# A change to a kernel

A Trainium2 kernel in Tile. Each change is traced through the code before it is run; then its result is given, and at the end why.

## The inputs

The reference program's inputs, by name, type and shape:

~~~text
x: float32 [8, 128, 36, 36]
L0_conv_c0: float32 [1, 128, 1, 1]
L0_conv_w_x: float32 [128, 128, 1, 1]
L0_conv_b_x: float32 [128]
L0_conv_w_qx: float32 [128, 128, 3, 3]
L0_conv_w_qc: float32 [128, 128, 3, 3]
L0_conv_w_kx: float32 [128, 128, 3, 3]
L0_conv_w_kc: float32 [128, 128, 3, 3]
L0_conv_w_vx: float32 [128, 128, 3, 3]
L0_conv_w_vc: float32 [128, 128, 3, 3]
L0_conv_w_z: float32 [128, 256, 1, 1]
L0_conv_b_z: float32 [128]
L0_conv_w_n: float32 [128, 256, 1, 1]
L0_conv_b_n: float32 [128]
L0_conv_w_h: float32 [128, 384, 1, 1]
L0_conv_b_h: float32 [128]
L0_conv_w_o: float32 [128, 128, 1, 1]
L0_conv_b_o: float32 [128]
L1_attn_mask: bool [4, 512]
L1_attn_Wq: float32 [128, 128]
L1_attn_bq: float32 [128]
L1_attn_Wk: float32 [128, 128]
L1_attn_bk: float32 [128]
L1_attn_w: float32 [128]
L1_attn_bw: float32 [1]
L1_ffn_gate_w: float32 [64, 128]
L1_ffn_gate_b: float32 [64]
L1_ffn_weight1: float32 [64, 129, 512]
L1_ffn_weight2: float32 [64, 513, 128]
~~~

## The kernel

This version passes the check below. Parts that the changes do not touch are left out, as marked.

~~~python
from collections import deque
from contextlib import ExitStack
from itertools import chain
import concourse.bass as bass
import concourse.tile as tile
from concourse import mybir
from concourse.masks import make_identity
from concourse._compat import with_exitstack
F32 = mybir.dt.float32
AF = mybir.ActivationFunctionType
ALU = mybir.AluOpType
AX = mybir.AxisListType
NB, C, H, W = 8, 128, 36, 36
N = H * W
HV, WV = H - 2, W - 2
HW = W // 2
D = HV * WV
CH = 432
NCH = N // CH
RC = H // NCH
T = 108
NT = N // T
TPC = CH // T
KT = [(j, min(128, N - j)) for j in range(0, N, 128)]
NKT = len(KT)
REM = KT[-1][1]
DT = 116
DTILES = [(o, min(DT, D - o)) for o in range(0, D, DT)]
NDT = len(DTILES)
KROWS = [(0, 12), (12, 11), (23, 11)]
G = 32
E, HID, O = 64, 512, 128
NHC = HID // 128
EG = 4
NGR = E // EG
NF = 8
FIVES = 4 * 5 * (NF // 2)
SLOTS = []
for m in range(NF // 2):
    for i in range(2):
        half = (m + i) % 2
        SLOTS.append((m, [slice(64 * half + 32 * h, 64 * half + 32 * h + 32) for h in range(2)]))
    SLOTS.append((NF // 2 + m, [slice(64 * h, 64 * h + 64) for h in range(2)]))
NP = len(SLOTS)
IN_TURN = [m + i for m in range(NF // 2) for i in (0, NF // 2)]
LAG = 3
SHIFT = 6.5
DVE_PAIRS = (2, 5, 8, 11)
PACE = 400
HALVES = [slice(0, 64), slice(64, 128)]
REM_BANKS = [[(q + i, rows) for i in range(2) for rows in HALVES] for q in (0, 2)]
REM_BANKS.append([(NF // 2 + i, slice(0, 128)) for i in range(4)])
REM_SLOTS = [REM_BANKS[:2], REM_BANKS[2:]]
@with_exitstack
def kernel_body(
    ctx: ExitStack,
    tc: tile.TileContext,
    x: bass.AP,
    c0: bass.AP,
    w_x: bass.AP,
    b_x: bass.AP,
    w_q: bass.AP,
    w_k: bass.AP,
    w_v: bass.AP,
# ... lines 65 to 82 left out
):
    nc = tc.nc
    mm = nc.tensor.matmul
    ctx.enter_context(tc.manual_schedule())
    const = ctx.enter_context(tc.tile_pool(name="const", bufs=1))
    small = ctx.enter_context(tc.tile_pool(name="small", bufs=3))
    dram = ctx.enter_context(
        tc.tile_pool(name="dram", bufs=1, space=bass.MemoryType.DRAM)
    )
    def loaded(ap, name, pool=const, tag=None):
        t = pool.tile(list(ap.shape), F32, tag=tag or name, name=name)
        nc.sync.dma_start(t, ap)
        return t
    kd = [dram.tile([NKT, 128, NF * 128], F32, tag=f"kd{b % 2}", name=f"kd{b}") for b in range(NB)]
    tokd = [dram.tile([N, C], F32, tag=f"tokd{b % 2}", name=f"tokd{b}") for b in range(NB)]
    t2d = [dram.tile([C, N], F32, tag=f"t2d{b}", name=f"t2d{b}") for b in range(NB)]
    gd = [dram.tile([E, N], F32, tag=f"gd{b}", name=f"gd{b}") for b in range(NB)]
    pooled_s = const.tile([128, E * NB + 32 - NB], F32, tag="pooled", name="pooled")
    nc.gpsimd.memset(pooled_s[:, E * NB :], 0.0)
    pooled = pooled_s[:, : E * NB].rearrange("p (e b) -> p e b", b=NB)
    ident = const.tile([128, 128], F32, tag="ident", name="ident")
    make_identity(nc, ident)
    eod = dram.tile([NB, E, O], F32, tag="eod", name="eod")
    with ExitStack() as loop, ExitStack() as score:
        def pool(name, bufs, stack=loop, side="left", space=bass.MemoryType.SB):
            return stack.enter_context(
                tc.tile_pool(name=name, bufs=bufs, side=side, space=space)
            )
# ... lines 111 to 116 left out
        kstp = pool("kstp", 3, score, "right")
        qfp = pool("qfp", NF + 1, score, "right")
        lp = pool("lp", 3, score, "right")
        rpp = pool("rpp", 3, score, "right")
        acc = pool("acc", 2, score, "right")
        ps_d = pool("ps_d", 2, score, "right", bass.MemoryType.PSUM)
        ps_n = pool("ps_n", 4, space=bass.MemoryType.PSUM)
        def big_tile(name):
            return big.tile([128, NT * 128], F32, tag="big", name=name)
        def chunk_tile(name):
            return chunks.tile([128, CH], F32, tag="chunk", name=name)
        def aux(name):
            return ps_n.tile([128, 512], F32, tag="n", name=name)
        xs = {}
        def load_x(b):
            xs[b] = big_tile(f"x{b}")
            nc.sync.dma_start(xs[b][:, :N], x[b])
        raw_taps, turned_taps = {}, {}
        def load_raw_taps(w, name):
            h = big_tile(name)[:, : 12 * C].rearrange("p (y j c) -> p y j c", y=3, j=4)
            g = w.rearrange("i (y x) o -> i y x o", x=3)
            g1 = chunk_tile("g1")[:, : 3 * C].rearrange("p (y c) -> p y c", y=3)
            nc.sync.dma_start(h[:, :, 0, :], g[:, :, 0, :])
            nc.sync.dma_start(h[:, :, 3, :], g[:, :, 2, :])
            nc.sync.dma_start(g1, g[:, :, 1, :])
            raw_taps[name] = (h, g1)
# ... lines 143 to 157 left out
        bw_s = const.tile([128, 1], F32, tag="bw", name="bw_s")
# ... lines 159 to 161 left out
        neg_half = const.tile([128, NT], F32, tag="neg_half", name="neg_half")
        nc.gpsimd.memset(neg_half, -0.5)
        ones = const.tile([128, 128], F32, tag="ones", name="ones")
        nc.gpsimd.memset(ones, 1.0)
        gavg = const.tile([C, C], F32, tag="gavg", name="gavg")
        gavg3 = gavg.rearrange("p (g r) -> p g r", r=C // G)
        nc.gpsimd.memset(gavg, G / C)
        nc.gpsimd.affine_select(
            out=gavg3, in_=gavg3, compare_op=ALU.is_ge, fill=0.0, base=0,
            pattern=[[-(C // G), G], [0, C // G]], channel_multiplier=1,
        )
        nc.gpsimd.affine_select(
            out=gavg3, in_=gavg3, compare_op=ALU.is_ge, fill=0.0, base=C // G - 1,
            pattern=[[C // G, G], [0, C // G]], channel_multiplier=-1,
        )
        pairs = const.tile([128, 2, 2], F32, tag="pairs", name="pairs")
        nc.gpsimd.memset(pairs, 0.0)
        for s in range(2):
            nc.gpsimd.memset(pairs[64 * s : 64 * s + 64, 1, s : s + 1], 1.0)
            for o in (32 * s, 64 + 32 * s):
                nc.gpsimd.memset(pairs[o : o + 32, 0, s : s + 1], 1.0)
        by_key = const.tile([128, 2, REM], F32, tag="by_key", name="by_key")
        for s in range(2):
            nc.vector.tensor_reduce(
                by_key[:, s, :], ident.rearrange("p (b m) -> p m b", m=REM), AX.X, ALU.add
            )
        xpad = one.tile([C, H + 2, W + 2], F32, tag="xpad", name="xpad")
        nc.gpsimd.memset(xpad, 0.0)
        xwin = one.tile([C, 4, (H + 2) * HW], F32, tag="xwin", name="xwin")
        for r in (0, H + 1):
            nc.gpsimd.memset(xwin[:, :, r * HW : (r + 1) * HW], 0.0)
        hb = const.tile([C, 1], F32, tag="hb", name="hb")
        def context():
# ... lines 195 to 198 left out
            for t in range(9):
                mm(pv[:, :1], wvc_s[:, t * C : (t + 1) * C], c0_s, start=(t == 0), stop=(t == 8))
            yield
            vc = small.tile([C, 1], F32, tag="vc", name="vc")
            nc.vector.tensor_copy(vc, pv[:, :1])
            yield
            ph = aux("ph")
            mm(ph[:, :1], wh_s[:, 2, :], vc, start=True, stop=True)
            yield
            nc.vector.tensor_add(hb, ph[:, :1], bh_s)
        LNEXP = "natural_log_exp_and_others"
        nc.scalar.preload_act_table_set(LNEXP)
        def plus_eps(var, eps, shape):
            ve = small.tile(shape, F32, tag="ve", name="ve")
            nc.vector.tensor_scalar(ve, var, eps, None, ALU.add)
            return ve
        def rsqrt(dst, ve):
            p, f = dst.shape
            nc.gpsimd.tensor_tensor(dst, ve, neg_half[:p, :f], ALU.pow)
        TAKE = (False, 1)
        def step(rest=1):
            return (False, rest)
        def matmuls(rest=0):
            return (True, rest)
        behind = [0]
        def bmm(out, lhsT, rhs, **kw):
            behind[0] += max(out.free_size(), 128) + 20
            mm(out, lhsT, rhs, **kw)
        def turned_to(out, in_, identity):
            behind[0] += 148
            nc.tensor.transpose(out, in_, identity)
        def conv_turns(taps, rows, y0, dst, inner):
            r0, nr = rows
            even, odd = ((1, slice(1, WV, 2)), (0, slice(0, WV, 2))) if inner else (
                (0, slice(0, W, 2)), (0, slice(1, W, 2)))
            for j in range(4):
                ps = aux("pc")[:, : nr * HW]
                for dy in range(3):
                    bmm(ps, taps[:, dy, j, :],
                        xwin[:, j, (y0 + dy + r0) * HW : (y0 + dy + r0 + nr) * HW],
                        start=(dy == 0), stop=(dy == 2))
                yield TAKE
                ps = ps.rearrange("p (a b) -> p a b", b=HW)
                for (t0, cols), used in ((even, j < 3), (odd, j > 0)):
                    if used:
                        d = dst[:, :, cols]
                        m = ps[:, :, t0 : t0 + d.shape[-1]]
# ... lines 246 to 252 left out
        def turn_taps(name, eng):
            h, g1 = raw_taps[name]
            half = chunk_tile("half")[:, : 3 * C].rearrange("p (y c) -> p y c", y=3)
            eng.tensor_add(half, h[:, :, 0, :], h[:, :, 3, :])
            eng.tensor_scalar(half, half, 0.5, None, ALU.mult)
            eng.tensor_scalar(g1, g1, 0.5, None, ALU.mult)
            eng.tensor_add(h[:, :, 1, :], half, g1)
            eng.tensor_sub(h[:, :, 2, :], half, g1)
            turned_taps[name] = dram.tile([C, 12 * C], F32, tag=name, name=f"{name}_d")
            nc.sync.dma_start(turned_taps[name], h.rearrange("p y j c -> p (y j c)"))
        def load_taps(name):
            if name in raw_taps:
                return raw_taps.pop(name)[0]
            t = big_tile(name)[:, : 12 * C]
            nc.sync.dma_start(t, turned_taps[name])
            return t.rearrange("p (y j c) -> p y j c", y=3, j=4)
        taps = {}
        def normal(b):
# ... lines 271 to 276 left out
            st = small.tile([C, NCH, 6], F32, tag="gn_st", name="gn_st")
# ... lines 278 to 280 left out
            mv = small.tile([C, 2], F32, tag="gn_mv", name="gn_mv")
# ... lines 282 to 286 left out
            gm = small.tile([C, 1], F32, tag="gm", name="gm")
            nc.vector.tensor_copy(gm, pm[:, :1])
            dev = small.tile([C, 1], F32, tag="dev", name="dev")
# ... lines 290 to 299 left out
            rs = small.tile([C, 1], F32, tag="gn_rs", name="gn_rs")
# ... lines 301 to 307 left out
            bxn = small.tile([C, 1], F32, tag="bxn", name="bxn")
# ... lines 309 to 329 left out
        def grid(t, width):
            return t.rearrange("p (a b) -> p a b", b=width)
        def conv_keys(b):
            k = convolved["k"] = big_tile("k0")
            if b == 0:
                taps["k"] = load_taps("wk_t")
            for r0, nr in KROWS:
                yield from conv_turns(
                    taps["k"], (r0, nr), 1, grid(k[:, r0 * WV : (r0 + nr) * WV], WV), True
                )
        def layer0(b):
# ... lines 341 to 371 left out
            for c in range(NCH):
                cols = slice(c * CH, (c + 1) * CH)
                q = chunk_tile("q0")
# ... lines 375 to 378 left out
                def total(j):
                    n = DTILES[j][1]
                    of = ex[0] if j == 1 else tot
                    nc.gpsimd.tensor_add(tot[:n], of[:n], ex[j][:n])
                ax = chunk_tile("ax0")
                for j0 in range(0, NDT + 2, 2):
                    for o, n in DTILES[j0 : j0 + 2]:
                        ps = aux("s0")
                        bmm(ps[:n, :CH], k[:, o : o + n], q, start=True, stop=True)
                        yield TAKE
                        e = chunk_tile("e0")
                        nc.scalar.activation(e[:n], ps[:n, :CH], AF.Exp)
                        ex.append(e)
                        if len(ex) > 2:
                            total(len(ex) - 2)
                        yield matmuls()
                    if j0 == 0:
                        continue
                    if j0 == NDT:
# ... lines 398 to 400 left out
                        pt = aux("pt0")
                        bmm(pt[:, :CH], ones[:DT], tot[:DT], start=True, stop=True)
                        yield TAKE
                        nc.scalar.activation(ri, pt[:, :CH], AF.Ln)
# ... lines 405 to 420 left out
                bmm(px[:, :CH].rearrange("p (a b) -> p a b", b=W), wh_s[:, 0, :],
                   xpad[:, 1 + c * RC : 1 + (c + 1) * RC, 1 : 1 + W], start=True, stop=True)
                yield TAKE
                nc.vector.tensor_add(hp[:, cols], px[:, :CH], ax)
# ... lines 425 to 429 left out
            for c in range(NCH):
                cols = slice(c * CH, (c + 1) * CH)
                po = aux("po0")
                bmm(po[:, :CH], wo_s, hp[:, cols], start=True, stop=True)
                yield TAKE
                nc.vector.scalar_tensor_tensor(
                    r[:, cols], po[:, :CH], bo_s, r[:, cols], ALU.add, ALU.add
                )
                yield matmuls()
        def signs():
            sign = big_tile("sign")[:, : NF * 128]
            nc.gpsimd.memset(sign, 0.0)
            for n, first, half in ((5, 0, sign[:, : NF * 64]), (6, FIVES, sign[:, NF * 64 :])):
                groups = NF * 64 >> n
                for r in range(n):
                    v = half.rearrange("p (g h b l) -> p g h b l", g=groups, b=2, l=2**r)
                    for bit, value in ((0, -1.0), (1, 1.0)):
                        w = v[:, :, :, bit, :]
                        nc.gpsimd.affine_select(
                            out=w, in_=w, compare_op=ALU.not_equal, fill=value, base=-first - r,
                            pattern=[[-n, groups], [0, 2 ** (n - 1 - r)], [0, 2**r]],
                            channel_multiplier=1,
                        )
            return sign
        feat = {}
        def features(sign):
            for name, wt_s in zip(("a_q", "a_k"), w_in):
                tp = aux("w_t")
                nc.tensor.transpose(tp[:, :C], wt_s, ident)
                yield
                wT = chunk_tile("wT")[:, :C]
                nc.vector.tensor_copy(wT, tp[:, :C])
                yield
                a = const.tile([C, NF * 128], F32, tag=name, name=name)
                for o in range(0, NF * 128, 512):
                    pa = aux("pa")
                    mm(pa, wT, sign[:, o : o + 512], start=True, stop=True)
                    yield
                    nc.vector.tensor_copy(a[:, o : o + 512], pa)
                feat[name] = a
            wb = small.tile([128, 2], F32, tag="wb", name="wb")
            nc.vector.tensor_copy(wb[:, 0:1], w1_s)
            nc.vector.tensor_add(wb[:, 1:2], bq_s, bk_s)
            yield
            pcs = aux("pcs")
            for q in range(NF):
                mm(pcs[:, 2 * q : 2 * q + 2], sign[:, q * 128 : (q + 1) * 128], wb,
                   start=True, stop=True)
            yield
            cs_s = const.tile([128, NF], F32, tag="cs", name="cs_s")
            fb_s = const.tile([128, NF], F32, tag="fb", name="fb_s")
            pcs2 = pcs[:, : 2 * NF].rearrange("p (q t) -> p q t", t=2)
            nc.vector.tensor_copy(cs_s, pcs2[:, :, 0])
            nc.vector.tensor_scalar(fb_s, pcs2[:, :, 1], -SHIFT, None, ALU.add)
            absw = small.tile([128, 1], F32, tag="absw", name="absw")
            nc.vector.tensor_scalar(absw, w1_s, -1.0, None, ALU.mult)
            nc.vector.tensor_tensor(absw, absw, w1_s, ALU.max)
            yield
            psw = aux("psw")
            mm(psw[:, :1], ones, absw, start=True, stop=True)
            yield
            eb_s = const.tile([128, 1], F32, tag="eb", name="eb_s")
            nc.vector.tensor_sub(eb_s, bw_s, psw[:, :1])
            feat.update(cs_s=cs_s, fb_s=fb_s, eb_s=eb_s)
        prepared, made = {}, set()
        def tokens(b):
            r = xs.pop(b)
            tok = big_tile("tok")[:, : NKT * C].rearrange("p (t c) -> p t c", c=C)
            st = small.tile([128, NKT, 6], F32, tag="ln_st", name="ln_st")
            mv = small.tile([128, NKT, 2], F32, tag="ln_mv", name="ln_mv")
            nc.gpsimd.memset(mv, 1.0)
            yield matmuls(2)
            for g in range(0, NKT, 4):
                tp = aux("tpl")
                some = list(range(g, min(g + 4, NKT)))
                for t in some:
                    o, n = KT[t]
# ... lines 507 to 532 left out
            rs = small.tile([128, NKT], F32, tag="ln_rs", name="ln_rs")
            rsqrt(rs, ve)
            xh = big_tile("xh")[:, : NKT * (C + 1)].rearrange("p (t c) -> p t c", c=C + 1)
            nc.gpsimd.memset(xh[:, :, C : C + 1], 1.0)
            yield matmuls(3)
            for g in range(0, NKT, 2):
                tp = aux("tpn")
                some = list(range(g, min(g + 2, NKT)))
                for t in some:
                    o, n = KT[t]
                    turned_to(tp[:n, (t - g) * C : (t - g + 1) * C], r[:, o : o + n], ident)
                yield TAKE
                for t in some:
                    n = KT[t][1]
                    nc.vector.tensor_scalar(
                        xh[:n, t, :C], tp[:n, (t - g) * C : (t - g + 1) * C],
                        mv[:n, t, 0:1], rs[:n, t : t + 1], ALU.subtract, ALU.mult,
                    )
                yield matmuls()
            xT = big_tile("xT")[:, :N]
            yield matmuls(2)
            for g in range(0, NKT, 4):
                tp = aux("tpc")
                some = list(range(g, min(g + 4, NKT)))
                for t in some:
                    o, n = KT[t]
# ... lines 559 to 565 left out
            xr = two.tile([128, C + 1], F32, tag="xr", name="xr")
# ... lines 567 to 569 left out
        def keys(b, tiles):
            xT = prepared[b][1]
            yield matmuls(1)
            for t in tiles:
                o, n = KT[t]
                first = (b, t) == (0, order[0])
                if first:
                    kf_of[0] = kfp.tile([128, NF, 128], F32, tag="kf", name="kf")
                for q0 in (0, NF // 2):
                    some = slice(q0, q0 + NF // 2)
                    pk = aux("pk1").rearrange("p (q t) -> p q t", t=128)
                    for q in range(NF // 2):
                        bmm(pk[:, q, :n], a_k[:, (q0 + q) * 128 : (q0 + q + 1) * 128],
                           xT[:, o : o + n], start=True, stop=True)
                    yield TAKE
                    if first:
                        ks = kf_of[0][:, some, :]
                    else:
                        ks = kstp.tile([128, NF // 2, 128], F32, tag="ks", name="ks")
                    nc.scalar.activation(ks[:, :, :n], pk[:, :, :n], AF.Exp)
                    kd3 = kd[b][t].rearrange("p (q t) -> p q t", t=128)[:, some, :]
                    if n == REM:
                        for x in range(2):
                            nc.gpsimd.tensor_scalar(
                                ks[:, :, (x + 1) * n : (x + 2) * n], ks[:, :, :n],
                                pairs[:, min(q0, 1), x : x + 1], None, ALU.mult,
                            )
                        nc.sync.dma_start(kd3[:, :, : 2 * n], ks[:, :, n : 3 * n])
                    else:
                        nc.sync.dma_start(kd3, ks)
                    if q0 > 0:
                        made.add((b, t))
                    yield matmuls()
        def query_block(b, c, q, qf):
            xT = prepared[b][1]
            pq = aux("pq1")
            bmm(pq[:, :CH], a_q[:, q * 128 : (q + 1) * 128], xT[:, c * CH : (c + 1) * CH],
               start=True, stop=True)
            yield TAKE
            nc.scalar.activation(qf[:, 0, :], pq[:, :CH], AF.Exp, bias=fb_s[:, q : q + 1])
            nc.gpsimd.tensor_scalar(
                qf[:, 1, :], qf[:, 0, :], cs_s[:, q : q + 1], None, ALU.mult
            )
            yield matmuls()
        attended = {}
        early = {}
        def attend_early(b, c, es):
            xh, _, xr = prepared[b]
            held = [chunk_tile("sums") for _ in range(TPC // 2)]
            for i in range(TPC):
                at = (i % 2) * (C + 1)
                sums = early[i] = held[i // 2][:T, at : at + C + 1]
                for some in (order[:5], order[6 : NKT - 2] + order[5:6]):
                    pa = aux("pa1")[:T, : C + 1]
                    weigh(pa, i, some, es, xh, xr)
                    yield TAKE
                    if some[0] == order[0]:
                        nc.vector.tensor_copy(sums, pa)
                    else:
                        nc.vector.tensor_add(sums, pa, sums)
                    yield matmuls()
        def weigh(pa, i, some, es, xh, xr):
            for j in some:
                if j < NKT - 1:
                    e, v = es[j][:, i * T : (i + 1) * T], xh[:, j, :]
                else:
                    rows = slice(32 * i, 32 * i + REM)
                    e, v = es[j][rows, :T], xr[rows]
                bmm(pa, e, v, start=(j == some[0]), stop=(j == some[-1]))
        def attend(b, c, es):
            xh, _, xr = prepared[b]
            if c == 0:
                t2 = big_tile("t2").rearrange("p (t c) -> p t c", c=128)
                mv = two.tile([T, NT, 2], F32, tag="t2_mv", name="t2_mv")
                attended[b] = (t2, mv)
            t2, mv = attended[b]
            own = range(c * TPC, (c + 1) * TPC)
            for at in own:
                nc.sync.dma_start(t2[:T, at, :], tokd[b][at * T : (at + 1) * T])
            for i, at in enumerate(own):
                if i in early:
                    parts, sums = (order[NKT - 2 :],), early[i]
                else:
                    parts = (range(6), range(6, NKT))
                    sums = two.tile([T, C + 1], F32, tag="sums", name="sums")
# ... lines 655 to 662 left out
                inv = small.tile([T, 1], F32, tag="inv", name="inv")
# ... lines 664 to 667 left out
                st = small.tile([T, 6], F32, tag="t2_st", name="t2_st")
# ... lines 669 to 675 left out
        def gating(b):
            yield from gate_logits(b, range(NCH))
            yield from gate_tokens(b)
        logits = {}
        def gate_logits(b, chunks):
            t2, mv = attended[b]
            if b not in logits:
                logits[b] = (
                    big_tile("probs")[:E, :N],
                    small.tile([E, NCH], F32, tag="mx", name="mx"),
# ... lines 686 to 691 left out
            rs = small.tile([T, len(tiles)], F32, tag="t2_rs", name="t2_rs")
            rsqrt(rs, ve)
            yield matmuls()
            def turned(c, name):
                tp = aux("tp2")
                for j in range(TPC):
                    turned_to(tp[:, j * T : (j + 1) * T], t2[:T, c * TPC + j, :], ident[:T, :T])
                return tp, chunk_tile(name)
# ... lines 700 to 731 left out
        def gate_tokens(b):
            t2, _ = attended.pop(b)
            pr, mx = logits.pop(b)
            nm = small.tile([E, 1], F32, tag="nm", name="nm")
# ... lines 736 to 738 left out
            tot = small.tile([E, 1], F32, tag="tot", name="tot")
            nc.scalar.activation(pr, pr, AF.Exp, bias=nm, accum_out=tot)
            yield step(2)
            inv = small.tile([E, 1], F32, tag="ginv", name="ginv")
# ... lines 743 to 749 left out
            top = small.tile([E, 8], F32, tag="top", name="top")
            nc.vector.max(out=top, in_=pr)
            yield step()
            gt = big_tile("gt")[:E, :N]
            nc.vector.match_replace(out=gt, in_to_replace=top, in_values=pr, imm_value=0.0)
            yield step(2)
            (nc.vector if b == NB - 1 else nc.gpsimd).tensor_sub(gt, pr, gt)
            nc.sync.dma_start(gd[b], gt)
            yield matmuls(3)
            half = NT // 2
            gT = []
            for g in range(2):
                tp = aux("tpg")
                for j in range(half):
                    t = g * half + j
                    turned_to(
                        tp[:T, j * E : (j + 1) * E], gt[:, t * T : (t + 1) * T], ident[:E, :E]
                    )
                yield TAKE
                gT.append(chunk_tile("gT")[:T, : half * E].rearrange("p (t e) -> p t e", e=E))
                nc.vector.tensor_copy(
                    gT[g], tp[:T, : half * E].rearrange("p (t e) -> p t e", e=E)
                )
                yield matmuls(g)
            pp = aux("ppool")
            for t in range(NT):
                bmm(pp[:, :E], t2[:T, t, :], gT[t // half][:, t % half, :],
                    start=(t == 0), stop=(t == NT - 1))
            yield TAKE
# ... lines 779 to 781 left out
        def residuals(n):
            for b in range(n):
                res.append(big_tile("res")[:, :N])
                nc.sync.dma_start(res[b], t2d[b])
                yield step()
        def drain(*gens):
            for g in gens:
                for _ in g:
                    pass
        order = list(range(NKT - 1))
        order.insert(5, NKT - 1)
        units = [(b, c, j) for b in range(NB) for c in range(NCH) for j in order]
        slots = []
        for u, (b, c, j) in enumerate(units):
            slots += [(u, k) for k in range(len(REM_SLOTS) if j == NKT - 1 else NP)]
        kf_of, qf_of, lq_of, live = {}, {}, {}, {}
        def prefetch(u):
            if u < len(units) and u not in kf_of:
                b, c, j = units[u]
                assert (b, j) in made
                n = 128 if j < NKT - 1 else 32
                kf = kfp.tile([128, NF, 128], F32, tag="kf", name="kf")
                nc.sync.dma_start(
                    kf[:, :, :n], kd[b][j].rearrange("p (q t) -> p q t", t=128)[:, :, :n]
                )
                kf_of[u] = kf
        def new_block(b, c, q):
            qf = qfp.tile([128, 2, CH], F32, tag="qf", name="qf")
            qf_of[b, c, q] = qf
            return query_block(b, c, q, qf)
        def products(u, k, part, outs):
            b, c, j = units[u]
            kf = kf_of[u]
            if j < NKT - 1:
                q, rows = SLOTS[k]
                for h in range(2):
                    mm(outs[h][:, :CH], kf[rows[h], q, :], qf_of[b, c, q][rows[h], part, :],
                       start=True, stop=True)
                return
            for out, bank in zip(outs, REM_SLOTS[k]):
                for i, (q, rows) in enumerate(bank):
                    mm(out[32 * i : 32 * i + 32, :CH], kf[rows, q, :32],
                       qf_of[b, c, q][rows, part, :], start=True, stop=True)
        def banks(u, k):
            return 2 if units[u][2] < NKT - 1 else len(REM_SLOTS[k])
        def denominators(p):
            if p >= len(slots):
                return
            u, k = slots[p]
            d = ps_d.tile([128, 2, 512], F32, tag="d", name="d")
            n = banks(u, k)
            products(u, k, 0, [d[:, h, :] for h in range(n)])
            if k % 2 == 0:
                lq_of[u, k // 2] = lp.tile([128, 4, CH], F32, tag="lq", name="lq")
            lq = lq_of[u, k // 2]
            o = 2 * (k % 2)
            nc.scalar.activation(lq[:, o : o + n, :], d[:, :n, :CH], AF.Ln)
            if k % 2 == 1:
                some = lq[:, : o + n, :]
                nc.scalar.activation(some, some, AF.Exp, scale=-1.0)
        def numerators(p):
            ns = [ps_n.tile([128, 512], F32, tag="n", name="n") for _ in range(banks(*slots[p]))]
            products(*slots[p], 1, ns)
            return [ps[:, :CH] for ps in ns]
        def terms(p, ns):
            u, k = slots[p]
            lq = lq_of[u, k // 2]
            o = 2 * (k % 2)
            mult = nc.vector.tensor_mul
            rem = units[u][2] == NKT - 1
            if k in DVE_PAIRS and not rem:
                if k == DVE_PAIRS[0]:
                    live["d"] = acc.tile([128, CH], F32, tag="accd", name="accd")
                    mult(live["d"], ns[0], lq[:, o, :])
                    mult(ns[1], ns[1], lq[:, o + 1, :])
                    nc.vector.tensor_add(live["d"], ns[1], live["d"])
                else:
                    for h in range(2):
                        mult(ns[h], ns[h], lq[:, o + h, :])
                    for h in range(2):
                        nc.vector.tensor_add(live["d"], ns[h], live["d"])
            else:
                rp = rpp.tile([128, 2, CH], F32, tag="rp", name="rp")
                for h, n in enumerate(ns):
                    mult(rp[:, h, :], n, lq[:, o + h, :])
                if rem:
                    live.setdefault("rem", []).extend(rp[:, h, :] for h in range(len(ns)))
                elif k == 0:
                    live["r"] = rp
                elif k == 1:
                    live["p"] = acc.tile([128, 2, CH], F32, tag="accp", name="accp")
                    nc.gpsimd.tensor_add(live["p"], live["r"], rp)
                else:
                    nc.gpsimd.tensor_add(live["p"], live["p"], rp)
            if k % 2 == 1:
                lq_of.pop((u, k // 2))
        def sums(u):
            s = live.pop("p")
            nc.gpsimd.tensor_add(s[:, 0, :], s[:, 0, :], s[:, 1, :])
            d = live.pop("d")
            nc.gpsimd.tensor_add(d, s[:, 0, :], d)
            return d
        es = {}
        def exps(p, u, d):
            b, c, j = units[u]
            while urgent and len(es.get((b, c), ())) == 1:
                urgent.run(p)
            e = etp.tile([128, CH], F32, tag="e", name="e")
            nc.scalar.activation(e[:, : d.shape[-1]], d, AF.Exp, bias=eb_s)
            es.setdefault((b, c), {})[j] = e
            if (b, c) == (NB - 1, NCH - 1) and len(es[b, c]) == NKT - 2:
                urgent.append(attend_early(b, c, es[b, c]))
            if len(es[b, c]) == NKT:
                urgent.append(attend(b, c, es.pop((b, c))))
        def rem_scores(p, u, rps):
            yield matmuls(1)
            ps = aux("rem")
            for h, rp in enumerate(rps):
                for i in range(TPC):
                    mm(ps[32 * i : 32 * i + 32, :T], by_key.rearrange("p x m -> p (x m)"),
                       rp[:, i * T : (i + 1) * T], start=(h == 0), stop=(h == len(rps) - 1))
            behind[0] += 3 * (T + 20)
            yield TAKE
            exps(p + 2, u, ps[:, :T])
            yield matmuls()
        class Lane(deque):
            wants_matmuls, ready = True, 0
            def run(self, p):
                says = next(self[0], None)
                if says is None:
                    self.popleft()
                self.wants_matmuls, rest = says or (True, 0)
                self.ready = p + rest
            def due(self, p, wants_matmuls):
                return self and self.wants_matmuls == wants_matmuls and self.ready <= p
        first_of_all, urgent, gates, background = lanes = [Lane() for _ in range(4)]
        balance = [0]
        def take_turns(p, k):
            for lane in lanes:
                if lane.due(p, False) and (k not in DVE_PAIRS or lane is first_of_all):
                    lane.run(p)
        def matmul_turn(p, k):
            before = behind[0]
            for lane in lanes:
                while lane.due(p, True) and behind[0] == before:
                    paced = balance[0] < 0 or k + 1 in DVE_PAIRS
                    if lane is not first_of_all and paced or lane is gates and urgent:
                        break
                    lane.run(p)
            balance[0] = min(balance[0] - (behind[0] - before) + PACE, 2 * PACE)
        drain(normal(0))
        for name in ("wv_t", "wq_t"):
            turn_taps(name, nc.gpsimd)
        sign = signs()
        drain(conv_keys(0))
        aside = chain(context(), features(sign))
        for i, _ in enumerate(layer0(0)):
            if i > 8:
                next(aside, None)
        drain(aside)
        a_q, a_k, cs_s, fb_s, eb_s = (feat[n] for n in ("a_q", "a_k", "cs_s", "fb_s", "eb_s"))
        drain(tokens(0), keys(0, order[:1]))
        for i, q in enumerate(IN_TURN):
            if i < 3:
                drain(new_block(0, 0, q))
            else:
                first_of_all.append(new_block(0, 0, q))
        for p in range(LAG):
            denominators(p)
        drain(keys(0, order[1:3]))
        prefetch(1)
        urgent.append(keys(0, order[3:]))
        pending = deque()
        for p, (u, k) in enumerate(slots):
            b, c, j = units[u]
            rem = j == NKT - 1
            if k == 0:
                prefetch(u + 2)
                if c == 0 and j == 1:
                    if b > 0:
                        gates.append(gating(b - 1))
                    if b == NB - 1:
                        gates.append(residuals(4))
                    if b + 1 < NB:
                        background.extend(
                            (normal(b + 1), conv_keys(b + 1), layer0(b + 1), tokens(b + 1),
                             keys(b + 1, range(NKT)))
                        )
            take_turns(p, k)
            ns = numerators(p)
            denominators(p + LAG)
            terms(p, ns)
            if pending and pending[0][0] <= p:
                exps(p, *pending.popleft()[1:])
            last = p + 1 == len(slots) or slots[p + 1][0] != u
            if j == order[-1] and u + 1 < len(units) and k % 3:
                used = IN_TURN.index(SLOTS[k][0]) + 1
                if used < NF:
                    first_of_all.append(new_block(*units[u + 1][:2], IN_TURN[used]))
            elif j == order[-2] and last and u + 2 < len(units):
                first_of_all.append(new_block(*units[u + 2][:2], IN_TURN[0]))
            matmul_turn(p, k)
            if last and rem:
                first_of_all.append(rem_scores(p, u, live.pop("rem")))
            elif last:
                pending.append((p + 7, u, sums(u)))
        while pending:
            exps(p, *pending.popleft()[1:])
        take_turns(len(slots), 0)
        assert not first_of_all and not gates and not background
        score.close()
        wts = ctx.enter_context(
            tc.tile_pool(name="wts", bufs=9, side="right", reuse_waits="tile")
        )
        hidp = ctx.enter_context(tc.tile_pool(name="hidp", bufs=2, side="right"))
        biases = ctx.enter_context(tc.tile_pool(name="biases", bufs=1, side="right"))
        ps_last = ctx.enter_context(
            tc.tile_pool(name="ps_last", bufs=4, side="right", space=bass.MemoryType.PSUM)
# ... lines 1000 to 1002 left out
        for g in range(NGR + 2):
            if g < NGR:
                to_load.append((w1s, g))
            if g >= 2:
                to_load.append((w2s, g - 2))
        def load_next():
            of, g = to_load.popleft()
            es = slice(g * EG, (g + 1) * EG)
            of[g] = wts.tile([128, EG, HID], F32, tag="w", name="w")
            if of is w1s:
                nc.sync.dma_start(of[g], weight1[es, :128, :].rearrange("e d h -> d e h"))
            else:
                nc.sync.dma_start(
                    of[g], weight2[es, :HID, :].rearrange("e (p c) o -> p e (c o)", c=NHC)
                )
        urgent.run(len(slots))
        for _ in range(9):
            load_next()
        b1_s = biases.tile([E, HID], F32, tag="b1", name="b1_s")
        nc.sync.dma_start(b1_s, weight1[:, 128, :])
        b2_s = biases.tile([128, O], F32, tag="b2", name="b2_s")
        for h in range(2):
            nc.sync.dma_start(b2_s[E * h : E * (h + 1)], weight2[:, HID, :])
        drain(*urgent)
        gates = [[etp.tile([128, CH], F32, tag="e", name="gates") for _ in range(NCH)]
                 for _ in range(NB // 2)]
        def load_gates(b):
            half = slice(E * (b % 2), E * (b % 2) + E)
            for c in range(NCH):
                nc.sync.dma_start(gates[b // 2][c][half], gd[b][:, c * CH : (c + 1) * CH])
        for b in range(NB - 1):
            load_gates(b)
        res.append(big_tile("res")[:, :N])
        nc.sync.dma_start(res[4], t2d[4])
        drain(gate_tokens(NB - 1))
    last = ctx.enter_context(tc.tile_pool(name="last", bufs=1))
    def aux(name):
        return ps_last.tile([128, 512], F32, tag="aux", name=name)
    for b in range(len(res), NB):
        res.append(big_tile("res")[:, :N])
        nc.sync.dma_start(res[b], t2d[b])
    load_gates(NB - 1)
    out_s = last.tile([128, NGR, O], F32, tag="out_s", name="out_s")
    hidden, hidden_t, sums_of = {}, {}, {}
    def inner(g):
        ph = aux("phid")
        of_group = ident[:E, g * EG : (g + 1) * EG].rearrange("p (q x) -> p q x", x=1)
        which = hidp.tile([E, EG * 32], F32, tag="which", name="which")
# ... lines 1051 to 1053 left out
        mm(ph, which, b1_s, start=True, stop=False)
# ... lines 1055 to 1058 left out
        x = hidp.tile([128, HID], F32, tag="hid", name="hid")
        nc.scalar.activation(x, ph, AF.Gelu)
        hidden[g] = x
    def turned(g):
        x = hidden.pop(g)
        pt = aux("phT")
        for c in range(NHC):
            nc.tensor.transpose(pt[:, c * 128 : (c + 1) * 128], x[:, c::NHC], ident)
        xt = hidp.tile([128, NHC, 128], F32, tag="hidT", name="hidT")
        nc.vector.tensor_copy(xt.rearrange("p c b -> p (c b)"), pt)
        hidden_t[g] = xt
# ... lines 1070 to 1090 left out
        for _ in range(min(1 + (g >= 2), len(to_load))):
# ... lines 1092 to 1096 left out
    for h in range(NB // 2):
        eos.append(last.tile([128, O], F32, tag=f"eo{h}", name="eo"))
# ... lines 1099 to 1112 left out
def kernel(**inputs):
# ... lines 1114 to 1119 left out
    def taps(w):
        return w.transpose(1, 2, 3, 0).reshape(C, 9, C)
    def column(v):
        return v.reshape(-1, 1)
# ... lines 1124 to 1154 left out
    for name, v in laid.items():
        v = _np.ascontiguousarray(v)
        arrays[f"in_{name}_dram"] = v
        args.append(
            nc.dram_tensor(
# ... lines 1160 to 1162 left out
    args.append(nc.dram_tensor("out_0_dram", (NB, C, N), F32, kind="ExternalOutput").ap())
# ... lines 1164 to 1168 left out
~~~

## The check

Each version is built for the chip and then run in the instruction-level simulator with its race detector on. The run must end, and the outputs must be finite and agree with the reference within bounds. A version can fail by a data race, a semaphore race, a deadlock, NaN or inf, wrong values, a read of memory that it has not written, or a refusal by the build. The simulator fills memory that was never written with NaN and refuses most reads of bytes that still belong to an earlier tile. Tile gives a tile its slot at its first write; tiles of one tag take their slots in the order in which the code first writes them, while other ready work may be reordered; a deadlock over slots is found when the kernel is built.

## Change 1, to the kernel above

~~~diff
--- before.py
+++ after.py
@@ -1,6 +1,6 @@
 from collections import deque
 from contextlib import ExitStack
-from itertools import chain
+from itertools import chain, zip_longest
 import concourse.bass as bass
 import concourse.tile as tile
 from concourse import mybir
@@ -37,19 +37,25 @@
 FIVES = 4 * 5 * (NF // 2)
 SLOTS = []
 for m in range(NF // 2):
-    for i in range(2):
-        half = (m + i) % 2
-        SLOTS.append((m, [slice(64 * half + 32 * h, 64 * half + 32 * h + 32) for h in range(2)]))
-    SLOTS.append((NF // 2 + m, [slice(64 * h, 64 * h + 64) for h in range(2)]))
+    for blocks, half in (
+        ((m,), m % 2),
+        ((m,), (m + 1) % 2),
+        ((NF // 2 + m // 2, NF // 2 + 2 + m // 2), m % 2),
+    ):
+        rows = [slice(64 * half + 32 * h, 64 * half + 32 * h + 32) for h in range(2)]
+        SLOTS.append((blocks, rows))
 NP = len(SLOTS)
-IN_TURN = [m + i for m in range(NF // 2) for i in (0, NF // 2)]
+IN_TURN = [0, 4, 6, 1, 2, 3, 5, 7]
+NEXT_AT = {1: 4, 5: 6, 6: 1, 7: 2, 8: 3, 10: 5, 11: 7}
 LAG = 3
 SHIFT = 6.5
 DVE_PAIRS = (2, 5, 8, 11)
 PACE = 400
 HALVES = [slice(0, 64), slice(64, 128)]
-REM_BANKS = [[(q + i, rows) for i in range(2) for rows in HALVES] for q in (0, 2)]
-REM_BANKS.append([(NF // 2 + i, slice(0, 128)) for i in range(4)])
+REM_BANKS = [[((q + i,), rows) for i in range(2) for rows in HALVES] for q in (0, 2)]
+REM_BANKS.append([
+    ((NF // 2 + m, NF // 2 + 2 + m), rows) for m in range(2) for rows in HALVES
+])
 REM_SLOTS = [REM_BANKS[:2], REM_BANKS[2:]]
 @with_exitstack
 def kernel_body(
@@ -174,12 +180,11 @@
             out=gavg3, in_=gavg3, compare_op=ALU.is_ge, fill=0.0, base=C // G - 1,
             pattern=[[C // G, G], [0, C // G]], channel_multiplier=-1,
         )
-        pairs = const.tile([128, 2, 2], F32, tag="pairs", name="pairs")
+        pairs = const.tile([128, 2], F32, tag="pairs", name="pairs")
         nc.gpsimd.memset(pairs, 0.0)
         for s in range(2):
-            nc.gpsimd.memset(pairs[64 * s : 64 * s + 64, 1, s : s + 1], 1.0)
             for o in (32 * s, 64 + 32 * s):
-                nc.gpsimd.memset(pairs[o : o + 32, 0, s : s + 1], 1.0)
+                nc.gpsimd.memset(pairs[o : o + 32, s : s + 1], 1.0)
         by_key = const.tile([128, 2, REM], F32, tag="by_key", name="by_key")
         for s in range(2):
             nc.vector.tensor_reduce(
@@ -439,17 +444,23 @@
         def signs():
             sign = big_tile("sign")[:, : NF * 128]
             nc.gpsimd.memset(sign, 0.0)
-            for n, first, half in ((5, 0, sign[:, : NF * 64]), (6, FIVES, sign[:, NF * 64 :])):
-                groups = NF * 64 >> n
-                for r in range(n):
-                    v = half.rearrange("p (g h b l) -> p g h b l", g=groups, b=2, l=2**r)
+            def filled(w, value, first, pattern):
+                nc.gpsimd.affine_select(
+                    out=w, in_=w, compare_op=ALU.not_equal, fill=value, base=-first,
+                    pattern=pattern, channel_multiplier=1,
+                )
+            at = NF * 64
+            for n, first, groups, top in ((5, 0, 16, None), (6, FIVES, 8, -1.0), (6, FIVES, 8, 1.0)):
+                part = sign[:, at - NF * 64 : at - NF * 64 + groups * 32]
+                at += groups * 32
+                for r in range(5):
+                    v = part.rearrange("p (g h b l) -> p g h b l", g=groups, b=2, l=2**r)
                     for bit, value in ((0, -1.0), (1, 1.0)):
-                        w = v[:, :, :, bit, :]
-                        nc.gpsimd.affine_select(
-                            out=w, in_=w, compare_op=ALU.not_equal, fill=value, base=-first - r,
-                            pattern=[[-n, groups], [0, 2 ** (n - 1 - r)], [0, 2**r]],
-                            channel_multiplier=1,
-                        )
+                        filled(v[:, :, :, bit, :], value, first + r,
+                               [[-n, groups], [0, 2 ** (4 - r)], [0, 2**r]])
+                if top is not None:
+                    filled(part.rearrange("p (g l) -> p g l", g=groups), top, first + 5,
+                           [[-n, groups], [0, 32]])
             return sign
         feat = {}
         def features(sign):
@@ -592,7 +603,7 @@
                         for x in range(2):
                             nc.gpsimd.tensor_scalar(
                                 ks[:, :, (x + 1) * n : (x + 2) * n], ks[:, :, :n],
-                                pairs[:, min(q0, 1), x : x + 1], None, ALU.mult,
+                                pairs[:, x : x + 1], None, ALU.mult,
                             )
                         nc.sync.dma_start(kd3[:, :, : 2 * n], ks[:, :, n : 3 * n])
                     else:
@@ -813,15 +824,21 @@
             b, c, j = units[u]
             kf = kf_of[u]
             if j < NKT - 1:
-                q, rows = SLOTS[k]
-                for h in range(2):
-                    mm(outs[h][:, :CH], kf[rows[h], q, :], qf_of[b, c, q][rows[h], part, :],
-                       start=True, stop=True)
+                blocks, rows = SLOTS[k]
+                for q in blocks:
+                    for h in range(2):
+                        mm(outs[h][:, :CH], kf[rows[h], q, :],
+                           qf_of[b, c, q][rows[h], part, :],
+                           start=(q == blocks[0]), stop=(q == blocks[-1]))
+                    yield
                 return
             for out, bank in zip(outs, REM_SLOTS[k]):
-                for i, (q, rows) in enumerate(bank):
-                    mm(out[32 * i : 32 * i + 32, :CH], kf[rows, q, :32],
-                       qf_of[b, c, q][rows, part, :], start=True, stop=True)
+                for i, (blocks, rows) in enumerate(bank):
+                    for q in blocks:
+                        mm(out[32 * i : 32 * i + 32, :CH], kf[rows, q, :32],
+                           qf_of[b, c, q][rows, part, :],
+                           start=(q == blocks[0]), stop=(q == blocks[-1]))
+            yield
         def banks(u, k):
             return 2 if units[u][2] < NKT - 1 else len(REM_SLOTS[k])
         def denominators(p):
@@ -830,7 +847,7 @@
             u, k = slots[p]
             d = ps_d.tile([128, 2, 512], F32, tag="d", name="d")
             n = banks(u, k)
-            products(u, k, 0, [d[:, h, :] for h in range(n)])
+            yield from products(u, k, 0, [d[:, h, :] for h in range(n)])
             if k % 2 == 0:
                 lq_of[u, k // 2] = lp.tile([128, 4, CH], F32, tag="lq", name="lq")
             lq = lq_of[u, k // 2]
@@ -839,10 +856,13 @@
             if k % 2 == 1:
                 some = lq[:, : o + n, :]
                 nc.scalar.activation(some, some, AF.Exp, scale=-1.0)
-        def numerators(p):
-            ns = [ps_n.tile([128, 512], F32, tag="n", name="n") for _ in range(banks(*slots[p]))]
-            products(*slots[p], 1, ns)
-            return [ps[:, :CH] for ps in ns]
+        def numerators(p, ns):
+            for _ in range(banks(*slots[p])):
+                ns.append(ps_n.tile([128, 512], F32, tag="n", name="n"))
+            yield from products(*slots[p], 1, ns)
+        def in_rounds(*gens):
+            for _ in zip_longest(*gens):
+                pass
         def terms(p, ns):
             u, k = slots[p]
             lq = lq_of[u, k // 2]
@@ -942,12 +962,12 @@
         a_q, a_k, cs_s, fb_s, eb_s = (feat[n] for n in ("a_q", "a_k", "cs_s", "fb_s", "eb_s"))
         drain(tokens(0), keys(0, order[:1]))
         for i, q in enumerate(IN_TURN):
-            if i < 3:
+            if i < 4:
                 drain(new_block(0, 0, q))
             else:
                 first_of_all.append(new_block(0, 0, q))
         for p in range(LAG):
-            denominators(p)
+            drain(denominators(p))
         drain(keys(0, order[1:3]))
         prefetch(1)
         urgent.append(keys(0, order[3:]))
@@ -968,16 +988,14 @@
                              keys(b + 1, range(NKT)))
                         )
             take_turns(p, k)
-            ns = numerators(p)
-            denominators(p + LAG)
-            terms(p, ns)
+            ns = []
+            in_rounds(numerators(p, ns), denominators(p + LAG))
+            terms(p, [ps[:, :CH] for ps in ns])
             if pending and pending[0][0] <= p:
                 exps(p, *pending.popleft()[1:])
             last = p + 1 == len(slots) or slots[p + 1][0] != u
-            if j == order[-1] and u + 1 < len(units) and k % 3:
-                used = IN_TURN.index(SLOTS[k][0]) + 1
-                if used < NF:
-                    first_of_all.append(new_block(*units[u + 1][:2], IN_TURN[used]))
+            if j == order[-1] and u + 1 < len(units) and k in NEXT_AT:
+                first_of_all.append(new_block(*units[u + 1][:2], NEXT_AT[k]))
             elif j == order[-2] and last and u + 2 < len(units):
                 first_of_all.append(new_block(*units[u + 2][:2], IN_TURN[0]))
             matmul_turn(p, k)
~~~

### Trace

1. Hunks in order.
 - Import: `zip_longest`.
 - `SLOTS` entries become (blocks, rows); `IN_TURN`, `NEXT_AT` and the third entry of `REM_BANKS` change.
 - `pairs` shrinks from [128,2,2] to [128,2], and its reader in `keys` follows.
 - `signs` lays out columns 512..1023 anew.
 - `products`, `denominators` and `numerators` become generators. Two-block slots accumulate into tags "n" and "d". `in_rounds` interleaves them.
 - The prologue drains four query blocks and drains `denominators`.
 - The main loop appends new "qf" tiles through `NEXT_AT`.

2. `SLOTS` by hand. m=0 gives (0) half 0, (0) half 1, (4,6) half 0. m=1 gives (1) half 1, (1) half 0, (4,6) half 1. m=2 gives (2) twice and (5,7) half 0. m=3 gives (3) twice and (5,7) half 1. That is 12 slots, so `NP` and `DVE_PAIRS` keep their meaning. Each half gives two 32-row groups: 16 five-channel groups and 8 six-channel groups, all covered once.

3. Does `signs` put both halves of a six-channel group on the same rows of blocks 4 and 6? `at` starts at 512. The first part is 0:512 (16*32) and `at` becomes 1024. The second is 512:768 and `at` becomes 1280; the third is 768:1024. Columns 512:768 are blocks 4 and 5 with top -1, and 768:1024 are blocks 6 and 7 with top +1, for the same groups. Group g has columns 512+32g and 768+32g: groups 0..3 in (4,6), 4..7 in (5,7), at equal rows. The view for r has shape groups x 2^(4-r) x 2^r, as the pattern says; the top fill has groups x 32 and channel first+5+6g. With first=80 the last channel is 80+5+42=127. The 64 features of each group remain, split over two blocks.

4. `features` computes `cs_s` and `fb_s` from `sign` by block q, so they follow the new columns without another edit. Key and query both use the same `sign`.

5. Remainder tile. All blocks now use `pairs[:, x:x+1]`, one on rows 32x and 64+32x. For a 64-row half, lhsT `kf[rows, q, :32]` holds 16 keys masked to the first 32 rows and 16 masked to the second. Output partitions 32i..32i+31 therefore hold two groups. The third bank has m in (0,1) times two halves, four entries of two groups: eight groups. Blocks 4+m and 6+m are added at equal rows, which matches step 3. Readers of the old third dimension of `pairs`: the only printed one is changed.

6. Accumulation flags. In a full tile, q=4 writes `outs[0]` and `outs[1]` with start, then q=6 adds with stop. Between the two rounds come the other generator's matmuls, into another pool's banks. The Trainium skill's PSUM page says a start clears bits over its own bank and the quadrants written, so a start in "d" leaves "n" alone. In the remainder bank, groups i are completed one after another on 32-partition quadrants, so no start falls inside an open group of the same quadrant.

7. Could two TensorE row tiles collide in one bank? For h=0 and h=1 the 32-row tiles differ, but so do the banks. The second block repeats the same rows into the same bank, so both writes come from one row tile, and the TensorE page says matmuls complete in program order. The third remainder bank mixes rows 0:64 and 64:128 across quadrants i. The measured collision in the PSUM page is per bank x quadrant; each quadrant here sees a single row tile, since q=4+m and q=6+m share `rows`.

8. Generators. First `next` of `numerators` fills `ns` and issues block one; `denominators` allocates d and issues its first block. A one-block generator then continues to its `activation`, traced after all its matmuls, since `yield from` completes first. A two-block one reaches it a round later. `zip_longest` runs both to exhaustion, so `terms` sees complete `ns`. For p+LAG past the end, `return` ends the generator without a yield. The tiles of tag "n" are still first written in order ns[0], ns[1], and the remainder path yields once at its end.

9. Prologue. Blocks 0, 4, 6, 1 are drained; `denominators(0..2)` needs 0, 0, (4,6), and `denominators(3)` at p=0 needs 1. Lane `first_of_all` then holds 2, 3, 5, 7. Matmuls fall in `matmul_turn` at p=0,1,2,3 and the exps in `take_turns` at p=1,2,3,4. Slot 6 (block 2) is read at p=3, slot 8 (5,7) at p=5, slot 9 (block 3) at p=6. Each is written before its first read.

10. Steady state, last unit of a chunk. Block 0 was made after `order[-2]`. Appends at k=1,5,6,7,8,10,11 write blocks 4,6,1,2,3,5,7 in `take_turns` at k=2,6,7,8,9,11 and the next unit's k=0. Reads by `denominators`: slot 2 (4,6) at k=11, slot 3 (block 1) at next k=0, slot 6 at next k=3, slot 8 (5,7) at next k=5. All follow the writes.

11. "qf" slots, 9 of them. Eight old blocks plus the new block 0 fill them. New 4 takes old 0, last read by `numerators` at k=1; its write is traced at k=2. New 6 takes old 1, last read k=4, written k=6. New 1 takes old 4 (k=5), written 7. New 2 takes old 6 (k=5), written 8. New 3 takes old 2 (k=7), written 9. New 5 takes old 3 (k=10), written 11. New 7 takes old 5 (k=11), written next k=0. The following block 0 takes old 7. No write precedes the reads it waits for, so no cycle.

12. Does the shifted lane starve `background`, tripping `assert (b, j) in made`? Old lane matmuls were at k=1,2,4,5,7,8,10, new at 1,5,6,7,8,10,11. Turns 1,4,7,10 are closed to background by `k + 1 in DVE_PAIRS`, so one further open turn is spent per chunk. This is about one turn in roughly 120. The bodies of `layer0` and `tokens` are partly left out, so the margin cannot be counted; nothing printed shows it to be tight.

13. Weighing. Layout, flags, slot rotation and write-before-read order all close. The riskiest new access is slot 2's denominator at k=11 reading new block 6; `NEXT_AT` entry `5: 6` closes it with a write at k=6. The residual doubt is the background pace of step 12. The forecast is a pass.

Verdict before the run: it passes the check (chance of passing: 86 in 100).

### Result

The version passed the check. It also gave the right result on a Trainium2 chip.

## Why change 1 passed

A near version read memory that it had not written, or went out of bounds:

~~~text
RuntimeError: Attempt to read data for sbuf tensor qf_1051 (id: 119) accessed memory that's uninitialized
~~~

From that version to this one:

~~~diff
--- before.py
+++ after.py
@@ -963,5 +963,5 @@
         drain(tokens(0), keys(0, order[:1]))
         for i, q in enumerate(IN_TURN):
-            if i < 3:
+            if i < 4:
                 drain(new_block(0, 0, q))
             else:
~~~

The easiest break was the start of the main loop. `LAG = 3`, so at p=0 `denominators(p + LAG)` reads slot 3, whose block is 1. The new `IN_TURN = [0, 4, 6, 1, 2, 3, 5, 7]` puts block 1 fourth, and `if i < 4:` drains it before the loop.

With `if i < 3:` block 1 goes to `first_of_all`. `new_block` has already made its tile, but nothing has written it. A `Lane` starts with `wants_matmuls` true, so `take_turns` at p=0 skips it. Its matmul comes in `matmul_turn` at p=0, and its `nc.scalar.activation(qf[:, 0, :], ...)` only at p=1, after the code has traced slot 3's read. The message names an uninitialized `qf` tile; that it is block 1 is likely, since the message names no block.

The old kernel kept `i < 3` safely because its order began 0, 4, 1, and slot 2 needed only block 4.

Later blocks follow the same count: 2, 3, 5, 7 are exponentiated at p=1 to 4 and first read at p=3, 6, 5, 5.

The deciding rule comes from the code and the check: a dependency follows traced order, so a tile's write must be traced before its first read. The chip run was right as well.

The trace in hindsight. Step 9 decided it: it set "Blocks 0, 4, 6, 1 are drained" against "`denominators(3)` at p=0 needs 1", the exact line the near version undoes. Steps 10 and 11 recount correctly: seven writes at k=2, 6, 7, 8, 9, 11 and the next 0, within nine slots. Step 13 named slot 2's read at k=11 as riskiest; the near run shows the prologue was the tighter place. Step 12 rested on left-out parts of `layer0` and `tokens`; the pass settles that background work is made in time. It also settles, in simulator and on chip, the doubts of steps 3 to 7 over layout, flags and row tiles.

To carry over. When a change reorders the blocks that a lagged pipeline consumes, recount how many must be produced before the loop: every block read by slots 0 to LAG must be written before the first trip's read-ahead is traced.
